# A change to a kernel

A Trainium2 kernel in Tile. Each change is traced through the code before it is run; then its result is given, and at the end why.

## The inputs

From the reference program:

~~~python
kernel_name = 'mk_cond_seq_d4_seqx_r4_36b2bd'
~~~

The reference program's inputs, by name, type and shape:

~~~text
x: float32 [64, 64, 256]
cond_256: float32 [64, 64]
L0_cond_norm_w: float32 [256, 64]
L0_cond_up_w: float32 [2048, 256]
L0_cond_down_w: float32 [256, 1024]
L1_cond_attn_gamma_w: float32 [256, 64]
L1_cond_attn_beta_w: float32 [256, 64]
L1_cond_W_q: float32 [256, 256]
L1_cond_W_k: float32 [256, 256]
L1_cond_W_v: float32 [256, 256]
L1_cond_W_o: float32 [256, 256]
L1_cond_attn_alpha_w: float32 [256, 64]
L1_cond_ffn_gamma_w: float32 [256, 64]
L1_cond_ffn_beta_w: float32 [256, 64]
L1_cond_gate_w: float32 [1024, 256]
L1_cond_hidden_w: float32 [1024, 256]
L1_cond_out_w: float32 [256, 1024]
L1_cond_out_b: float32 [256]
L1_cond_ffn_alpha_w: float32 [256, 64]
L2_cond_weight: float32 [256]
L2_cond_bias: float32 [256]
L2_cond_lin_w: float32 [256, 64]
L2_cond_lin_b: float32 [256]
L3_cond_Wd: float32 [128, 256]
L3_cond_bd: float32 [128]
L3_cond_Wu: float32 [256, 128]
L3_cond_bu: float32 [256]
L3_cond_Wdd: float32 [32768, 64]
L3_cond_bdd: float32 [32768]
L3_cond_Wdu: float32 [32768, 64]
L3_cond_bdu: float32 [32768]
~~~

## The kernel

This version passes the check below.

~~~python
from contextlib import ExitStack
import concourse.bass as bass
import concourse.tile as tile
from concourse import mybir
from concourse.masks import make_identity
from concourse._compat import with_exitstack
F32 = mybir.dt.float32
F32R = mybir.dt.float32r
BF16 = mybir.dt.bfloat16
AF = mybir.ActivationFunctionType
ALU = mybir.AluOpType
AX = mybir.AxisListType
PSUM = bass.MemoryType.PSUM
DRAM = bass.MemoryType.DRAM
P = 128
NB = 64
L = 64
D = 256
NTOK = NB * L
T = 512
NBLK = NTOK // T
BB = T // L
TT = T // P
FF = 1024
BN = 128
X1 = 5
MAGIC = 12582912.0
V_NORM, V_AG, V_AB, V_AA, V_FG, V_FB, V_FA, V_LIN = range(8)
@with_exitstack
def tile_kernel(ctx: ExitStack, tc, xT, x, condT, cw, upT, downT, qkvT, woT, ghT, outT_w,
                vecs, rows, g1, g2, gb, out):
    nc = tc.nc
    const = ctx.enter_context(tc.tile_pool(name="const", bufs=1))
    wts = ctx.enter_context(tc.tile_pool(name="wts", bufs=1))
    main = ctx.enter_context(tc.tile_pool(name="main", bufs=1))
    dram = ctx.enter_context(tc.tile_pool(name="dram", bufs=1, space=DRAM))
    x1d = dram.tile([NTOK, D], F32, name="x1d")
    x2d = dram.tile([NTOK, D], F32, name="x2d")
    alphad = dram.tile([3, NB, D], F32, name="alphad")
    s1d = dram.tile([2, NB, 128, BN], F32, name="s1d")
    s2d = dram.tile([2, NB, 64, D], F32, name="s2d")
    pools = {}
    side = ExitStack()
    pools["kv"] = side.enter_context(tc.tile_pool(name="kv", bufs=1, side="right"))
    phase = ExitStack()
    pools["a"] = phase.enter_context(tc.tile_pool(name="a", bufs=1))
    pools["ps"] = phase.enter_context(tc.tile_pool(name="psa", bufs=1, space=PSUM))
    pools["tags"] = dict(mm=8)
    uid = [0]
    def bank(tag):
        uid[0] += 1
        tags = pools["tags"]
        if tag not in tags:
            tag = "mm"
        return pools["ps"].tile([P, 512], F32, tag=tag, bufs=tags[tag], name=f"{tag}_{uid[0]}")
    def banks(tag, n):
        uid[0] += 1
        return pools["ps"].tile([P, n, 512], F32, tag=tag, bufs=pools["tags"][tag], name=f"{tag}_{uid[0]}")
    def block(name):
        return main.tile([P, TT, D], F32, tag="x1", bufs=X1, name=name)
    def tok(ap, i):
        return ap[i * T:(i + 1) * T, :].rearrange("(t p) d -> p t d", p=P)
    def mm3(out, l, r, first, last):
        nc.tensor.matmul(out, lhsT=l[0], rhs=r[0], start=first, stop=False)
        nc.tensor.matmul(out, lhsT=l[0], rhs=r[1], start=False, stop=False)
        nc.tensor.matmul(out, lhsT=l[1], rhs=r[0], start=False, stop=last)
    def b3(ap):
        return ap.rearrange("p (b l) -> p b l", l=L)
    ordered = ExitStack()
    ordered.enter_context(tc.manual_schedule(engines={mybir.EngineType.PE, mybir.EngineType.Activation, mybir.EngineType.DVE, mybir.EngineType.Pool}))
    ident = const.tile([P, P], F32, name="ident")
    make_identity(nc, ident)
    nhalf = const.tile([P, TT], F32, name="nhalf")
    nc.gpsimd.memset(nhalf, -0.5)
    ct = const.tile([P, NB], F32, name="ct")
    cwn = main.tile([64, D], F32, tag="st", bufs=2, name="cwn")
    nc.sync.dma_start(out=ct[0:64], in_=condT)
    nc.sync.dma_start(out=cwn, in_=cw[:, V_NORM, :])
    nc.sync.dma_start(out=ct[64:128], in_=condT)
    gl = pools["a"].tile([P, NB], F32, name="gl")
    cv = const.tile([P, 8, 2, NB], F32, name="cv")
    vc = const.tile([P, 7, 2], F32, name="vc")
    w2 = const.tile([P, 2], F32, name="w2")
    par = const.tile([P, 2], F32, name="par")
    def bc(v, c, i):
        return cv[:, v, c, i * BB:(i + 1) * BB].unsqueeze(2).broadcast_to([P, BB, L])
    def cond_vector(cwv):
        pb = bank("mm")
        for c in range(2):
            nc.tensor.matmul(pb[:, c * NB:(c + 1) * NB], lhsT=cwv[:, c * P:(c + 1) * P], rhs=ct[0:64],
                             start=True, stop=True)
        return pb[:, 0:2 * NB].rearrange("p (c b) -> p c b", c=2)
    def cond_norm():
        nc.vector.tensor_scalar(cv[:, V_NORM], cond_vector(cwn), 1.0, None, ALU.add)
        nc.vector.tensor_scalar(gl, ct, 0.1, None, ALU.mult)
    crest = {}
    def cond_load():
        nc.sync.dma_start(out=vc, in_=vecs)
        bo = crest["bo"] = main.tile([NB, D], F32, tag="xg", bufs=2, name="bo")
        nc.sync.dma_start(out=bo, in_=rows[0:1, :].broadcast_to([NB, D]))
        for v0 in (1, 5):
            n = min(4, 8 - v0)
            cwt = crest[v0] = main.tile([64, 4, D], F32, tag="x1", bufs=X1, name=f"cwt{v0}")
            nc.sync.dma_start(out=cwt[:, :n], in_=cw[:, v0:v0 + n, :])
    def cond_rest():
        part = const.tile([P, 1], mybir.dt.int32, name="part")
        nc.gpsimd.iota(part, pattern=[[0, 1]], base=0, channel_multiplier=1)
        pbit = const.tile([P, 1], mybir.dt.int32, name="pbit")
        nc.vector.tensor_scalar(pbit, part, 16, None, ALU.bitwise_and)
        pf = const.tile([P, 1], F32, name="pf")
        nc.vector.tensor_copy(pf, pbit)
        nc.vector.tensor_scalar(par[:, 1:2], pf, 1.0 / 16.0, None, ALU.mult)
        nc.vector.tensor_scalar(par[:, 0:1], pf, -1.0 / 16.0, 1.0, ALU.mult, ALU.add)
        nc.vector.tensor_tensor(w2, vc[:, 1, :], vc[:, 1, :], ALU.mult)
        bo = crest["bo"]
        al = main.tile([NB, 3, D], F32, tag="xn", bufs=1, name="al")
        for v0 in (1, 5):
            n = min(4, 8 - v0)
            cwt = crest[v0]
            for v in range(v0, v0 + n):
                src = cond_vector(cwt[:, v - v0])
                if v != V_LIN:
                    nc.vector.tensor_copy(cv[:, v], src)
                    continue
                th = main.tile([P, 2, NB], F32, tag="st", bufs=2, name="th")
                for c in range(2):
                    nc.scalar.activation(th[:, c], src[:, c], AF.Tanh, bias=vc[:, 3, c:c + 1])
                    nc.vector.tensor_scalar(th[:, c], th[:, c], vc[:, 2, c:c + 1], vc[:, 1, c:c + 1],
                                            ALU.add, ALU.mult)
                    nc.vector.tensor_scalar(cv[:, v, c], th[:, c], vc[:, 2, c:c + 1], None, ALU.add)
            for i, v in enumerate((V_AA, V_FA)):
                if v0 <= v < v0 + n:
                    pb = bank("mm")
                    nc.tensor.matmul(pb[:NB, :D], lhsT=ct[0:64], rhs=cwt[:, v - v0], start=True, stop=True)
                    nc.vector.tensor_copy(al[:, i], pb[:NB, :D])
        nc.vector.tensor_tensor(al[:, 2], al[:, 1], bo, ALU.mult)
        nc.gpsimd.dma_start(out=alphad.rearrange("v b d -> b v d"), in_=al)
    class Splitter:
        def __init__(self, *jobs):
            self.todo = [(hi, lo, src.rearrange("(c p) n -> p c n", p=P), c, slice(j, j + step))
                         for hi, lo, src, kc, n, step in jobs for c in range(kc) for j in range(0, n, step)]
            self.there = []
        def load(self):
            if self.todo:
                hi, lo, v, c, js = self.todo.pop(0)
                uid[0] += 1
                st = main.tile([P, 512], F32, tag="st", bufs=2, name=f"st{uid[0]}")[:, :js.stop - js.start]
                nc.sync.dma_start(out=st, in_=v[:, c, js])
                self.there.append((hi[:, c, js], lo[:, c, js], st))
        def turn(self):
            if self.there:
                hi, lo, st = self.there.pop(0)
                nc.scalar.copy(hi, st)
                nc.vector.tensor_tensor(lo, st, hi.bitcast(F32), ALU.subtract)
            self.load()
    def two(pool, name, kc, n):
        return [pool.tile([P, kc, n], F32R, name=f"{name}{k}") for k in range(2)]
    qkv = two(wts, "qkv", 2, 3 * D)
    wo = two(wts, "wo", 2, D)
    def rsqrt(ss, scale, eps, name, n=TT):
        ms = main.tile([P, TT], F32, tag="ms", bufs=2, name=f"ms_{name}")
        nc.gpsimd.tensor_scalar(ms[:, :n], ss, scale, eps, ALU.mult, ALU.add)
        rs = main.tile([P, TT], F32, tag="rs", bufs=2, name=f"rs_{name}")
        nc.gpsimd.tensor_tensor(rs[:, :n], ms[:, :n], nhalf[:, :n], ALU.pow)
        return rs
    def rms(xb, name):
        ss = main.tile([P, TT], F32, tag="ss", bufs=2, name=f"ss{name}")
        for t in range(TT):
            junk = main.tile([P, D], F32, tag="junk", bufs=1, name=f"junk{name}_{t}")
            nc.scalar.activation(junk, xb[:, t], AF.Square, accum_out=ss[:, t:t + 1])
        return rsqrt(ss, 1.0 / D, 1e-6, name)
    def parts(name):
        return [main.tile([P, 2, T], F32R, tag=k, bufs=2, name=f"{k}{name}") for k in ("xh", "xl")]
    def split(hl, c, xs, eng=None):
        nc.scalar.copy(hl[0][:, c], xs)
        (eng or nc.vector).tensor_tensor(hl[1][:, c], xs, hl[0][:, c].bitcast(F32), ALU.subtract)
    def norm_tm(xb, rs, name):
        xn = main.tile([P, TT, D], F32, tag="xn", bufs=1, name=f"xn{name}")
        for t in range(TT):
            nc.vector.tensor_scalar(xn[:, t], xb[:, t], rs[:, t:t + 1], None, ALU.mult)
        return xn, parts(name)
    def norm_turn(xn, hl, i, c, vg, vb):
        pt = bank("mm")
        for t in range(TT):
            nc.tensor.transpose(pt[:, t * P:(t + 1) * P], xn[:, t, c * P:(c + 1) * P], ident)
        uid[0] += 1
        xg = main.tile([P, T], F32, tag="xg", bufs=2, name=f"xg{uid[0]}")
        nc.vector.tensor_tensor(b3(xg), b3(pt), bc(vg, c, i), ALU.mult)
        nc.gpsimd.tensor_tensor(b3(xg), b3(xg), bc(vb, c, i), ALU.add)
        return lambda: split(hl, c, xg, nc.gpsimd)
    def norm_fm(*args):
        norm_turn(*args)()
    def load_rows(which, tag, i):
        at = pools["bc"].tile([P, TT, D], F32, tag=tag, bufs=1, name=f"rows{which}_{i}")
        for h in range(2):
            src = alphad[which, i * BB:(i + 1) * BB, :].rearrange("(t h) d -> h t d", h=2)[h:h + 1]
            nc.sync.dma_start(out=at[h * 64:(h + 1) * 64], in_=src.broadcast_to([64, TT, D]))
        return at
    GC = 512
    gen_left = [(g, sd, k) for g, sd in ((g1, s1d), (g2, s2d)) for k in range(16384 // (2 * GC))]
    gen_loaded, gen_made = [], []
    def gen_load():
        if gen_left:
            g, sd, k = gen_left.pop(0)
            ks = slice(k * 2 * GC, (k + 1) * 2 * GC)
            uid[0] += 1
            gt = pools["a"].tile([P, 2 * GC], F32, tag="gt", bufs=4, name=f"gt{uid[0]}")
            nc.sync.dma_start(out=gt, in_=g[:, ks])
            gen_loaded.append((gt, sd.rearrange("s b x y -> b s (x y)")[:, :, ks]))
    def gen_make():
        if gen_loaded:
            gt, dst = gen_loaded.pop(0)
            pb = [bank("gen") for _ in range(2)]
            for s, c in ((0, 0), (1, 1), (0, 1), (1, 0)):
                h = slice(s * 64, (s + 1) * 64)
                nc.tensor.matmul(pb[s][c * 64:(c + 1) * 64], lhsT=gl[h], rhs=gt[h, c * GC:(c + 1) * GC],
                                 start=True, stop=True, tile_position=(64 * s, 64 * c))
            gen_made.append((pb, dst))
    def gen_store():
        if gen_made:
            pb, dst = gen_made.pop(0)
            uid[0] += 1
            stg = pools["a"].tile([P, 2, GC], F32, tag="stg", bufs=2, name=f"stg{uid[0]}")
            for s in range(2):
                nc.scalar.copy(stg[:, s], pb[s])
            for c in range(2):
                nc.gpsimd.dma_start(out=dst[:, :, c * GC:(c + 1) * GC], in_=stg[c * 64:(c + 1) * 64])
    def l0(hooks):
        pool = pools["a"]
        up = two(pool, "up", 2, 2 * FF)
        wq = pool.tile([P, 8, D], BF16, name="wq")
        sa = const.tile([P, 2], F32, name="sa")
        sb = const.tile([P, 4], F32, name="sb")
        wm = sb[:, 1:2]
        blk, til = {}, {}
        ups = {}
        def load_up(j, queue):
            js = slice(j * 512, (j + 1) * 512)
            ups[j] = main.tile([P, 2, 512], F32, tag="x1", bufs=X1, name=f"upst{j}")
            queue.dma_start(out=ups[j], in_=upT.rearrange("(c p) n -> p c n", p=P)[:, :, js])
        def split_half(j, c):
            js = slice(j * 512, (j + 1) * 512)
            st = ups[j]
            nc.scalar.copy(up[0][:, c, js], st[:, c])
            (nc.vector if c == 0 else nc.gpsimd).tensor_tensor(up[1][:, c, js], st[:, c],
                                                              up[0][:, c, js].bitcast(F32), ALU.subtract)
        def ternary():
            dv = downT.rearrange("(f p) d -> p f d", p=P)
            ones = main.tile([P, P], F32, tag="junk", bufs=1, name="ones")
            nc.gpsimd.memset(ones, 1.0)
            wd = [block(f"wd{j}") for j in range(2)]
            for j in range(2):
                nc.sync.dma_start(out=wd[j], in_=dv[:, 4 * j:4 * j + 4, :])
                wj = main.tile([P, 4, D], F32, tag="xn", bufs=1, name=f"wj{j}")
                nc.scalar.activation(wj, wd[j], AF.Abs, accum_out=sa[:, j:j + 1])
            til["wd"] = wd
            til["ones"] = ones
        def ternary_rest():
            wd, ones = til.pop("wd"), til.pop("ones")
            nc.vector.tensor_tensor(sb[:, 0:1], sa[:, 0:1], sa[:, 1:2], ALU.add)
            pb = bank("mm")
            nc.tensor.matmul(pb[:, 0:1], lhsT=ones, rhs=sb[:, 0:1], start=True, stop=True)
            nc.vector.tensor_scalar(sb[:, 1:2], pb[:, 0:1], 1.0 / (FF * D), 1e-5, ALU.mult, ALU.max)
            nc.vector.reciprocal(sb[:, 2:3], sb[:, 1:2])
            for j in range(2):
                wj = main.tile([P, 4, D], F32, tag="xn", bufs=1, name=f"wk{j}")
                nc.vector.tensor_scalar(wj, wd[j], sb[:, 2:3], MAGIC, ALU.mult, ALU.add)
                nc.vector.tensor_scalar(wj, wj, -MAGIC, 1.0, ALU.add, ALU.min)
                nc.vector.tensor_scalar(wq[:, 4 * j:4 * j + 4, :], wj, -1.0, None, ALU.max)
        def prep_load(i):
            xf = pool.tile([P, 2, T], F32, tag="xf", bufs=1, name=f"xf{i}")
            nc.sync.dma_start(out=xf, in_=xT.rearrange("(c p) t -> p c t", p=P)[:, :, i * T:(i + 1) * T])
            xt = block(f"xt{i}")
            nc.sync.dma_start(out=xt, in_=tok(x, i))
            blk[i] = [xt, xf, parts(f"l0_{i}"), None]
        def prep_part(i, c):
            xf, hl = blk[i][1:3]
            xs = main.tile([P, T], F32, tag="xg", bufs=2, name=f"xs{i}_{c}")
            nc.vector.tensor_tensor(b3(xs), b3(xf[:, c]), bc(V_NORM, c, i), ALU.mult)
            split(hl, c, xs)
        def prep_scale(i):
            blk[i][1] = rms(blk[i][0], f"l0_{i}")
        def upper(n, ch, part=None):
            i, t = divmod(n, TT)
            xt, rs, (xh, xl), _ = blk[i]
            ts = slice(t * P, (t + 1) * P)
            if ch == 0 and part != "rest":
                til[n] = pool.tile([P, FF], F32, tag="h", bufs=2, name=f"h{n}")
            h = til[n]
            if part != "rest":
                til[n, ch] = pg, pv = bank("up"), bank("up")
                for dst, off in ((pg, FF), (pv, 0)):
                    o = slice(off + ch * 512, off + (ch + 1) * 512)
                    for c in range(2):
                        mm3(dst, (xh[:, c, ts], xl[:, c, ts]), (up[0][:, c, o], up[1][:, c, o]), c == 0, c == 1)
            if part == "products":
                return
            pg, pv = til.pop((n, ch))
            g = pool.tile([P, 512], F32, tag="g", bufs=2, name=f"g{n}_{ch}")
            nc.scalar.activation(g, pg, AF.Gelu, scale=rs[:, t:t + 1])
            nc.vector.scalar_tensor_tensor(h[:, ch * 512:(ch + 1) * 512], pv, rs[:, t:t + 1], g,
                                           ALU.mult, ALU.mult)
        def quant(n):
            h = til[n]
            am = pool.tile([P, 4], F32, tag="am", bufs=4, name=f"am{n}")
            nc.vector.tensor_reduce(am[:, 0:1], h, AX.X, ALU.max, apply_absolute_value=True)
            nc.vector.tensor_scalar(am[:, 1:2], am[:, 0:1], 1e-5, 1.0 / 127.0, ALU.max, ALU.mult)
            nc.vector.reciprocal(am[:, 2:3], am[:, 1:2])
            nc.vector.tensor_scalar(h, h, am[:, 2:3], MAGIC, ALU.mult, ALU.add)
            q = pool.tile([P, FF], BF16, tag="q", bufs=2, name=f"q{n}")
            nc.vector.tensor_scalar(q, h, -MAGIC, 127.0, ALU.add, ALU.min)
            qt = pool.tile([P, 8, P], BF16, tag="qt", bufs=3, name=f"qt{n}")
            nc.sync.dma_start_transpose(out=qt, in_=q)
            til[n] = (am, qt)
        def lower(n):
            i, t = divmod(n, TT)
            am, qt = til.pop(n)
            if t == 0:
                blk[i][3] = block(f"x1_{i}")
            xt, x1 = blk[i][0], blk[i][3]
            nc.vector.tensor_scalar(am[:, 3:4], am[:, 1:2], wm, None, ALU.mult)
            py = bank("mm")
            for f in range(8):
                nc.tensor.matmul(py[:, :D], lhsT=qt[:, f, :], rhs=wq[:, f, :], start=f == 0, stop=f == 7)
            nc.vector.scalar_tensor_tensor(x1[:, t], py[:, :D], am[:, 3:4], xt[:, t], ALU.mult, ALU.add)
            if t == TT - 1:
                nc.gpsimd.dma_start(out=tok(x1d, i), in_=x1)
                del blk[i]
        load_up(2, nc.scalar)
        load_up(0, nc.scalar)
        prep_load(0)
        load_up(3, nc.scalar)
        load_up(1, nc.sync)
        nc.scalar.activation(sa, nhalf[:, 0:2], AF.Gelu)
        cond_norm()
        for _ in range(2):
            gen_load()
        split_half(2, 0)
        prep_part(0, 0)
        split_half(2, 1)
        prep_part(0, 1)
        split_half(0, 0)
        split_half(0, 1)
        prep_scale(0)
        upper(0, 0, "products")
        upper(1, 0, "products")
        gen_make()
        gen_make()
        for j in (3, 1):
            for c in range(2):
                split_half(j, c)
        upper(0, 0, "rest")
        upper(1, 0, "rest")
        gen_store()
        ternary()
        gen_store()
        gen_load()
        gen_load()
        N = NBLK * TT
        for n in range(N + 2):
            if n < N:
                if n > 1:
                    upper(n, 0)
                if n % 2 == 0 and n > 0:
                    gen_make()
                    gen_make()
                    gen_load()
                    gen_load()
                    gen_store()
                    gen_store()
                upper(n, 1)
                if n == 0:
                    ternary_rest()
                if n % TT == 0 and n // TT + 1 < NBLK:
                    prep_load(n // TT + 1)
                if n % TT == 1 and n // TT + 1 < NBLK:
                    prep_part(n // TT + 1, 0)
                    prep_part(n // TT + 1, 1)
                if n % TT == 2 and n // TT + 1 < NBLK:
                    prep_scale(n // TT + 1)
                quant(n)
            for hook in hooks.get(n, ()):
                hook()
            if n >= 2:
                lower(n - 2)
    ablk, units = {}, {}
    def a_start(i):
        a_load(i)
        a_begin(i)
        a_scale(i)
    def a_load(i):
        x1 = block(f"ax1_{i}")
        nc.sync.dma_start(out=x1, in_=tok(x1d, i))
        ablk[i] = dict(x1=x1)
    def a_begin(i):
        ablk[i]["rs"] = rms(ablk[i]["x1"], f"a{i}")
    def a_scale(i):
        ablk[i]["n"] = norm_tm(ablk[i]["x1"], ablk[i]["rs"], f"a{i}")
    def a_norm(i, c):
        norm_fm(*ablk[i]["n"], i, c, V_AG, V_AB)
    def a_val(i, tp):
        kv, vx = pools["kv"], pools["vx"]
        xh, xl = ablk[i]["n"][1]
        pv = bank("mm")
        for u in range(2):
            ts = slice((2 * tp + u) * P, (2 * tp + u + 1) * P)
            for c in range(2):
                mm3(pv[:, u * D:(u + 1) * D], (xh[:, c, ts], xl[:, c, ts]),
                    (qkv[0][:, c, 2 * D:], qkv[1][:, c, 2 * D:]), c == 0, c == 1)
        for e in range(2):
            nc.scalar.copy(vx[:, 2 * tp:2 * tp + 2, e, :, e * 16:(e + 1) * 16],
                           pv.rearrange("p (u e h d) -> p u e h d", u=2, e=2, d=16)[:, :, e])
        if tp == 0:
            return
        vb = kv.tile([P, TT, 2, 8, 32], F32, tag="vb", bufs=2, name=f"vb{i}")
        for e in range(2):
            for h in range(2):
                nc.sync.dma_start(out=vb[e * 64:(e + 1) * 64, :, h], in_=vx[h * 64:(h + 1) * 64, :, e])
        ablk[i]["vb"] = vb
        ablk[i]["qf"] = kv.tile([P, 2, T], F32, tag="qf", bufs=2, name=f"qf{i}")
        ablk[i]["kb"] = kv.tile([P, 2, BB, 2, L], F32, tag="kb", bufs=2, name=f"kb{i}")
    def a_qk(i, m, which):
        xh, xl = ablk[i]["n"][1]
        dst = bank("mm")
        o = slice(which * D + m * P, which * D + (m + 1) * P)
        for c in range(2):
            mm3(dst, (qkv[0][:, c, o], qkv[1][:, c, o]), (xh[:, c], xl[:, c]), c == 0, c == 1)
        if which == 0:
            nc.scalar.copy(ablk[i]["qf"][:, m], dst)
        else:
            for e in range(2):
                nc.scalar.activation(ablk[i]["kb"][:, m, :, e, :], b3(dst), AF.Copy, scale=par[:, e:e + 1])
    def a_ahead(i, k):
        [lambda: a_norm(i, 0), lambda: a_norm(i, 1), lambda: a_val(i, 0), lambda: a_val(i, 1),
         lambda: a_qk(i, 0, 1), lambda: a_qk(i, 0, 0), lambda: a_qk(i, 1, 1), lambda: a_qk(i, 1, 0)][k]()
    def a_score(w):
        i, tp = w // 2, w % 2
        pool = pools["b"]
        qf, kb = ablk[i]["qf"], ablk[i]["kb"]
        pS = banks("S", 4)
        for u in range(2):
            for m in range(2):
                for j in range(4):
                    js = slice(32 * j, 32 * (j + 1))
                    for h in range(2):
                        b = 4 * tp + 2 * u + h
                        nc.tensor.matmul(pS[h * 64:(h + 1) * 64, j, (2 * u + m) * P:(2 * u + m + 1) * P],
                                         lhsT=qf[js, m, b * L:(b + 1) * L],
                                         rhs=kb[js, m, b].rearrange("p e l -> p (e l)"),
                                         start=True, stop=True, tile_position=(32 * j, 64 * h))
        units[w] = dict(pS=pS, ex=[], pts=[], mx=pool.tile([P, 2, 32], F32, tag="mx", bufs=2, name=f"mx{w}"))
    def a_shift(w, e):
        pool, U = pools["b"], units[w]
        sv = U["pS"][:, 2 * e:2 * e + 2].rearrange("p j (a l) -> p (j a) l", l=L)
        ms = U["mx"][:, 0, 16 * e:16 * e + 16]
        nc.vector.tensor_reduce(ms, sv, AX.X, ALU.max)
        ex = pool.tile([P, 16, L], F32, tag="ex2", bufs=2, name=f"ex{w}_{e}")
        nc.vector.tensor_tensor(ex, sv, ms.unsqueeze(2).broadcast_to([P, 16, L]), ALU.subtract)
        U["ex"].append(ex)
    def a_exp(w, e):
        ex = units[w]["ex"][e]
        nc.scalar.activation(ex, ex, AF.Exp, scale=0.25)
    def a_sum(w, e):
        pool, U = pools["b"], units[w]
        nc.vector.tensor_reduce(U["mx"][:, 1, 16 * e:16 * e + 16], U["ex"][e], AX.X, ALU.add)
    def a_recip(w):
        pool, U = pools["b"], units[w]
        rz = U["rz"] = pool.tile([P, 4, 4, 2], F32, tag="rz", bufs=2, name=f"rz{w}")
        nc.vector.reciprocal(rz, U["mx"][:, 1].rearrange("p (j a h) -> p a j h", j=4, h=2))
    def a_rows(w):
        rp = units[w]["rp"] = pools["b"].tile([P, 32, 16], F32, tag="rp", bufs=1, name=f"rp{w}")
        nc.scalar.copy(rp, units[w]["rz"].rearrange("p a j h -> p (a j h)").unsqueeze(2).broadcast_to([P, 32, 16]))
    def a_turn(w, e):
        U = units[w]
        pv = U["ex"][e].rearrange("p (b h) l -> p b (h l)", h=2)
        pt = pools["b"].tile([P, 2, 512], F32, tag="pts", bufs=2, name=f"pts{w}_{e}")
        for k in range(2):
            pT = bank("mm")
            for a in range(4):
                nc.tensor.transpose(pT[:, a * P:(a + 1) * P], pv[:, 4 * k + a], ident)
            if w % 2 == 1 and k == 1:
                nc.vector.tensor_copy(pt[:, k], pT)
            else:
                nc.scalar.copy(pt[:, k], pT)
        U["pts"].append(pt)
    def a_weigh(w):
        i, tp = w // 2, w % 2
        pool = pools["b"]
        U = units.pop(w)
        pts, rp = U["pts"], U["rp"]
        po, vb = bank("po"), ablk[i]["vb"]
        for u in range(2):
            for m in range(2):
                for h in range(2):
                    o = (2 * u + m) * P + h * 64
                    for j in range(4):
                        nc.tensor.matmul(po[32 * j:32 * (j + 1), o:o + 64],
                                         lhsT=vb[:, 2 * tp + u, h, 4 * m + j, :], rhs=pts[j // 2][:, j % 2, o:o + 64],
                                         start=True, stop=True, tile_position=(0, 32 * j))
        of = pool.tile([P, 512], F32, tag="of", bufs=1, name=f"of{w}")
        nc.scalar.copy(of, po)
        pr = bank("mm")
        for a in range(4):
            nc.tensor.transpose(pr[:, a * P:(a + 1) * P], rp[:, 8 * a:8 * a + 8].rearrange("p h d -> p (h d)"), ident)
        nc.vector.tensor_tensor(of, of, pr, ALU.mult)
        units[w, "f"] = of
    def a_parts(w):
        pool = pools["b"]
        of = units.pop((w, "f"))
        oh = pool.tile([P, 512], F32R, tag="oh", bufs=3, name=f"oh{w}")
        ol = pool.tile([P, 512], F32R, tag="ol", bufs=3, name=f"ol{w}")
        nc.scalar.copy(oh, of)
        (nc.vector if w == 2 * NBLK - 1 else nc.gpsimd).tensor_tensor(ol, of, oh.bitcast(F32), ALU.subtract)
        units[w, "o"] = (oh, ol)
    def a_project(w):
        i, tp = w // 2, w % 2
        oh, ol = (o.rearrange("p (u c q) -> p u c q", u=2, c=2) for o in units.pop((w, "o")))
        if tp == 0:
            ablk[i]["x2"] = block(f"ax2_{i}")
        x1, at, x2 = ablk[i]["x1"], ablk[i]["at"], ablk[i]["x2"]
        py = bank("mm")
        for u in range(2):
            for c in range(2):
                mm3(py[:, u * D:(u + 1) * D], (oh[:, u, c], ol[:, u, c]), (wo[0][:, c], wo[1][:, c]),
                    c == 0, c == 1)
        dst = x2[:, 2 * tp:2 * tp + 2]
        nc.vector.tensor_tensor(dst, py.rearrange("p (t d) -> p t d", d=D), at[:, 2 * tp:2 * tp + 2], ALU.mult)
        nc.gpsimd.tensor_tensor(dst, dst, x1[:, 2 * tp:2 * tp + 2], ALU.add)
        if tp == 1:
            nc.gpsimd.dma_start(out=tok(x2d, i), in_=x2)
            del ablk[i]
    fblk, fun = {}, {}
    def f_start(i):
        f_load(i)
        f_begin(i)
        f_scale(i)
    def f_load(i):
        x2 = block(f"fx2_{i}")
        nc.sync.dma_start(out=x2, in_=tok(x2d, i))
        fblk[i] = dict(x2=x2)
    def f_begin(i):
        fblk[i]["rs"] = rms(fblk[i]["x2"], f"f{i}")
    def f_scale(i):
        fblk[i]["n"] = norm_tm(fblk[i]["x2"], fblk[i]["rs"], f"f{i}")
    def f_norm(i, c):
        norm_fm(*fblk[i]["n"], i, c, V_FG, V_FB)
    def f_rows(i):
        fblk[i]["at"] = load_rows(1, "alpha", i)
        ab = load_rows(2, "ab", i)
        x2 = fblk[i]["x2"]
        for tp in range(TT // 2):
            s = slice(2 * tp, 2 * tp + 2)
            nc.gpsimd.tensor_tensor(x2[:, s], x2[:, s], ab[:, s], ALU.add)
    def f_products(n):
        i, f = divmod(n, 8)
        gh = pools["gh"]
        xh, xl = fblk[i]["n"][1]
        pg, pv = bank("gh"), bank("gh")
        for dst, off in ((pg, 0), (pv, FF)):
            o = slice(off + f * P, off + (f + 1) * P)
            for c in range(2):
                mm3(dst, (gh[0][:, c, o], gh[1][:, c, o]), (xh[:, c], xl[:, c]), c == 0, c == 1)
        return pg, pv
    def f_inner(n):
        pg, pv = f_products(n)
        sg = main.tile([P, T], F32, tag="st", bufs=2, name=f"sg{n}")
        nc.scalar.activation(sg, pg, AF.Silu)
        nc.vector.tensor_tensor(sg, pv, sg, ALU.mult)
        return sg
    def f_keep(n):
        pg, pv = f_products(n)
        nc.scalar.copy(room[n][:, 0], pg)
        nc.vector.tensor_copy(room[n][:, 1], pv)
    def f_kept(n):
        g, v = room[n][:, 0], room[n][:, 1]
        nc.scalar.activation(g, g, AF.Silu)
        nc.vector.tensor_tensor(g, v, g, ALU.mult)
        return g
    def f_parts(n, sg):
        pool = pools["b"]
        h_hi = pool.tile([P, T], F32R, tag="oh", bufs=3, name=f"hhi{n}")
        h_lo = pool.tile([P, T], F32R, tag="ol", bufs=3, name=f"hlo{n}")
        nc.scalar.copy(h_hi, sg)
        nc.vector.tensor_tensor(h_lo, sg, h_hi.bitcast(F32), ALU.subtract)
        fun[n] = (h_hi, h_lo)
    def f_outer(n):
        i, f = divmod(n, 8)
        h_hi, h_lo = fun.pop(n)
        wout = pools["wout"]
        if f == 0:
            fblk[i]["acc"] = [bank("acc") for _ in range(2)]
        acc = fblk[i]["acc"]
        for t in range(TT):
            ts = slice(t * P, (t + 1) * P)
            mm3(acc[t // 2][:, (t % 2) * D:(t % 2 + 1) * D], (h_hi[:, ts], h_lo[:, ts]),
                (wout[0][:, f], wout[1][:, f]), f == 0 and t % 2 == 0, f == 7 and t % 2 == 1)
    def f_residual(i):
        pool = pools["c"]
        B = fblk[i]
        x2, at = B["x2"], B["at"]
        x3 = block(f"x3_{i}")
        st = pool.tile([P, TT, 6], F32, tag="bst", bufs=2, name=f"bst{i}")
        mv = pool.tile([P, TT, 2], F32, tag="bmv", bufs=2, name=f"bmv{i}")
        for tp in range(TT // 2):
            s = slice(2 * tp, 2 * tp + 2)
            nc.vector.tensor_tensor(x3[:, s], B["acc"][tp].rearrange("p (t d) -> p t d", d=D), at[:, s], ALU.mult)
        for tp in range(TT // 2):
            s = slice(2 * tp, 2 * tp + 2)
            nc.vector.tensor_tensor(x3[:, s], x3[:, s], x2[:, s], ALU.add)
            for t in (2 * tp, 2 * tp + 1):
                nc.vector.bn_stats(st[:, t], x3[:, t])
                nc.vector.bn_aggr(mv[:, t], st[:, t])
        rs = rsqrt(mv[:, :, 1], 1.0, 1e-5, f"ln{i}")
        for t in range(TT):
            nc.vector.tensor_scalar(x3[:, t], x3[:, t], mv[:, t, 0:1], rs[:, t:t + 1], ALU.subtract, ALU.mult)
        fblk[i] = dict(x3=x3)
    def f_weights(i):
        pool = pools["c"]
        fblk[i]["wd"], fblk[i]["wu"] = [], []
        for k in range(2):
            bs = slice(i * BB + 4 * k, i * BB + 4 * k + 4)
            wd = pool.tile([P, 4, 2, BN], F32, tag="wd", bufs=4, name=f"wd{i}_{k}")
            for c in range(2):
                nc.sync.dma_start(out=wd[:, :, c, :], in_=s1d[c, bs].rearrange("b d n -> d b n"))
            wu = pool.tile([P, 4, D], F32, tag="wu", bufs=4, name=f"wu{i}_{k}")
            for s in range(2):
                nc.sync.dma_start(out=wu[s * 64:(s + 1) * 64], in_=s2d[s, bs].rearrange("b n d -> n b d"))
            bias = pools["bias"]
            for w, row in ((wd.rearrange("p b c n -> p b (c n)"), bias[:, 0]), (wu, bias[:, 1])):
                nc.gpsimd.tensor_tensor(w, w, row.unsqueeze(1).broadcast_to([P, 4, D]), ALU.add)
            fblk[i]["wd"].append(wd)
            fblk[i]["wu"].append(wu)
    def f_adapt(i, c):
        B = fblk[i]
        if c == 0:
            B["x4"] = pools["c"].tile([P, 2, T], F32, tag="x4", bufs=2, name=f"x4_{i}")
        pt = bank("mm")
        for t in range(TT):
            nc.tensor.transpose(pt[:, t * P:(t + 1) * P], B["x3"][:, t, c * P:(c + 1) * P], ident)
        nc.vector.scalar_tensor_tensor(b3(B["x4"][:, c]), b3(pt), w2[:, c:c + 1], bc(V_LIN, c, i),
                                       ALU.mult, ALU.add)
    def f_down(i):
        B = fblk[i]
        pd = bank("mm")
        for b in range(BB):
            bl = slice(b * L, (b + 1) * L)
            for c in range(2):
                for s in range(2):
                    nc.tensor.matmul(pd[s * 64:(s + 1) * 64, bl], lhsT=B["wd"][b // 4][:, b % 4, c, s * 64:(s + 1) * 64],
                                     rhs=B["x4"][:, c, bl], start=c == 0, stop=c == 1, tile_position=(0, 64 * s))
        B["dn"] = pools["c"].tile([P, T], F32, tag="dn", bufs=1, name=f"dn{i}")
        nc.scalar.activation(B["dn"], pd, AF.Relu, bias=vc[:, 5, 0:1])
    def f_up(i):
        B = fblk.pop(i)
        yo = pools["c"].tile([P, 2, T], F32, tag="yo", bufs=1, name=f"yo{i}")
        for c in range(2):
            pu = bank("mm")
            for b in range(BB):
                bl = slice(b * L, (b + 1) * L)
                for s in range(2):
                    o = c * P + s * 64
                    nc.tensor.matmul(pu[s * 64:(s + 1) * 64, bl], lhsT=B["wu"][b // 4][:, b % 4, o:o + 64],
                                     rhs=B["dn"][:, bl], start=True, stop=True, tile_position=(0, 64 * s))
            nc.vector.scalar_tensor_tensor(yo[:, c], pu, vc[:, 4, c:c + 1], B["x4"][:, c], ALU.add, ALU.add)
            nc.sync.dma_start(out=out[c * P:(c + 1) * P, i * T:(i + 1) * T], in_=yo[:, c])
    def f_last(i):
        pool = pools["c"]
        B = fblk.pop(i)
        x2, at = B["x2"], B["at"]
        x3 = block(f"x3_{i}")
        H = T // 2
        st = pool.tile([P, TT, 6], F32, tag="bst", bufs=2, name=f"bst{i}")
        mv = pool.tile([P, TT, 2], F32, tag="bmv", bufs=2, name=f"bmv{i}")
        x4 = pool.tile([P, 2, T], F32, tag="x4", bufs=2, name=f"x4_{i}")
        rss = []
        for k in range(2):
            s = slice(2 * k, 2 * k + 2)
            nc.vector.tensor_tensor(x3[:, s], B["acc"][k].rearrange("p (t d) -> p t d", d=D), at[:, s], ALU.mult)
            nc.vector.tensor_tensor(x3[:, s], x3[:, s], x2[:, s], ALU.add)
            for t in (2 * k, 2 * k + 1):
                nc.vector.bn_stats(st[:, t], x3[:, t])
                nc.vector.bn_aggr(mv[:, t], st[:, t])
            rss.append(rsqrt(mv[:, s, 1], 1.0, 1e-5, f"ln{i}_{k}", 2))
        f_down(i - 1)
        f_up(i - 1)
        dn = pool.tile([P, T], F32, tag="dn", bufs=1, name=f"dn{i}")
        yo = pool.tile([P, 2, T], F32, tag="yo", bufs=1, name=f"yo{i}")
        for k in range(2):
            hs = slice(k * H, (k + 1) * H)
            for u in range(2):
                t = 2 * k + u
                nc.vector.tensor_scalar(x3[:, t], x3[:, t], mv[:, t, 0:1], rss[k][:, u:u + 1], ALU.subtract, ALU.mult)
            pt = bank("gh")
            for c in range(2):
                for u in range(2):
                    nc.tensor.transpose(pt[:, c * H + u * P:c * H + (u + 1) * P],
                                        x3[:, 2 * k + u, c * P:(c + 1) * P], ident)
            for c in range(2):
                nc.vector.scalar_tensor_tensor(
                    b3(x4[:, c, hs]), b3(pt[:, c * H:(c + 1) * H]), w2[:, c:c + 1],
                    cv[:, V_LIN, c, i * BB + 4 * k:i * BB + 4 * k + 4].unsqueeze(2).broadcast_to([P, 4, L]),
                    ALU.mult, ALU.add)
        for k in range(2):
            hs = slice(k * H, (k + 1) * H)
            pd = bank("mm")
            for b in range(4):
                bl = slice((4 * k + b) * L, (4 * k + b + 1) * L)
                for c in range(2):
                    for s in range(2):
                        nc.tensor.matmul(pd[s * 64:(s + 1) * 64, b * L:(b + 1) * L],
                                         lhsT=B["wd"][k][:, b, c, s * 64:(s + 1) * 64], rhs=x4[:, c, bl],
                                         start=c == 0, stop=c == 1, tile_position=(0, 64 * s))
            nc.scalar.activation(dn[:, hs], pd[:, :H], AF.Relu, bias=vc[:, 5, 0:1])
            pu = bank("gh")
            for b in range(4):
                bl = slice((4 * k + b) * L, (4 * k + b + 1) * L)
                for c in range(2):
                    for s in range(2):
                        o = c * P + s * 64
                        nc.tensor.matmul(pu[s * 64:(s + 1) * 64, c * H + b * L:c * H + (b + 1) * L],
                                         lhsT=B["wu"][k][:, b, o:o + 64], rhs=dn[:, bl],
                                         start=True, stop=True, tile_position=(0, 64 * s))
            for c in range(2):
                nc.vector.scalar_tensor_tensor(yo[:, c, hs], pu[:, c * H:(c + 1) * H], vc[:, 4, c:c + 1],
                                               x4[:, c, hs], ALU.add, ALU.add)
                nc.sync.dma_start(out=out[c * P:(c + 1) * P, i * T + k * H:i * T + (k + 1) * H], in_=yo[:, c, hs])
    vx = pools["vx"] = pools["kv"].tile([P, TT, 2, 8, 32], F32, name="vx")
    nc.gpsimd.memset(vx, 0.0)
    splits = Splitter((qkv[0], qkv[1], qkvT, 2, 3 * D, 256), (wo[0], wo[1], woT, 2, D, 256))
    hooks = {3: [cond_load], 4: [cond_rest], 7: [splits.load]}
    for n in range(8, 16):
        hooks[n] = [splits.turn]
    last = NBLK * TT
    hooks[last - 7] = [lambda: a_load(0)]
    hooks[last - 6] = [lambda: a_begin(0)]
    hooks[last - 5] = [lambda: a_scale(0), lambda: a_load(1)]
    hooks[last - 4] = [lambda: a_norm(0, 0), lambda: a_begin(1)]
    hooks[last - 3] = [lambda: a_norm(0, 1)]
    hooks[last - 2] = [lambda: a_scale(1)]
    hooks[last - 1] = [lambda: a_load(2), lambda: a_ahead(0, 2), lambda: a_ahead(0, 3), lambda: a_ahead(0, 4)]
    hooks[last] = [lambda: a_begin(2), lambda: a_norm(1, 0), lambda: a_ahead(0, 5), lambda: a_norm(1, 1), lambda: a_ahead(0, 6), lambda: a_scale(2), lambda: a_ahead(0, 7)]
    l0(hooks)
    phase.close()
    fw = ctx.enter_context(tc.tile_pool(name="fw", bufs=1, reuse_waits="tile"))
    pools["b"] = pools["bc"] = ctx.enter_context(tc.tile_pool(name="b", bufs=1, reuse_waits="tile"))
    phase = ExitStack()
    pools["ps"] = phase.enter_context(tc.tile_pool(name="psb", bufs=1, space=PSUM, reuse_waits="tile"))
    pools["tags"] = dict(S=1, mm=4)
    pools["gh"] = two(fw, "gh", 2, 2 * FF)
    pools["wout"] = two(fw, "wout", 8, D)
    splits = Splitter((*pools["gh"], ghT, 2, 2 * FF, 512), (*pools["wout"], outT_w, 8, D, 256))
    splits.load()
    N = NBLK * 8
    W = 2 * NBLK
    def rooms():
        kv = pools["kv"]
        k0 = kv.tile([P, 2, 2, T], F32, tag="kb", bufs=2, name="keep0")
        k1 = kv.tile([P, 2, T], F32, tag="qf", bufs=2, name="keep1")
        return [k0[:, 0], k0[:, 1], k1]
    def a_norm_turn(i, c):
        if i < NBLK:
            return norm_turn(*ablk[i]["n"], i, c, V_AG, V_AB)
        return norm_turn(*fblk[0]["n"], 0, c, V_FG, V_FB)
    late = []
    for w in range(W):
        i, tp = divmod(w, 2)
        todo = [lambda k=k: a_ahead(i + 1, k) for k in ((2, 3, 4) if tp == 0 else (5, 6, 7))]
        if i + 1 == NBLK:
            if tp == 0:
                room = rooms()
            todo = [lambda: f_keep(0), lambda: f_keep(1)] if tp == 0 else [lambda: f_keep(2), lambda: a_turn(w, 0)]
            todo.append(lambda: None)
        a_score(w)
        a_shift(w, 0)
        if w > 0:
            a_weigh(w - 1)
        a_shift(w, 1)
        if tp == 1:
            ablk[i]["at"] = load_rows(0, "alpha", i)
            if i + 3 < NBLK:
                a_load(i + 3)
            elif i + 3 == NBLK:
                f_load(0)
        if tp == 0 and w > 0:
            if i + 2 < NBLK:
                a_scale(i + 2)
            elif i + 2 == NBLK:
                f_scale(0)
        a_exp(w, 0)
        if w > 0:
            a_parts(w - 1)
        todo[0]()
        a_sum(w, 0)
        todo[1]()
        a_exp(w, 1)
        todo[2]()
        for rest in late:
            rest()
        late = []
        if tp == 0 and i + 2 <= NBLK:
            late = [a_norm_turn(i + 2, c) for c in range(2)]
        a_sum(w, 1)
        if w > 0:
            a_project(w - 1)
        a_recip(w)
        if 1 <= w < 14:
            splits.turn()
            if w % 4 == 0:
                splits.turn()
        if w < W - 1:
            a_turn(w, 0)
            a_turn(w, 1)
            a_rows(w)
        if tp == 1:
            if i + 3 < NBLK:
                a_begin(i + 3)
            elif i + 3 == NBLK:
                f_begin(0)
    phase.close()
    pools["ps"] = ctx.enter_context(tc.tile_pool(name="psc", bufs=1, space=PSUM, reuse_waits="tile"))
    pools["tags"] = dict(gh=4, mm=2, acc=2)
    a_turn(W - 1, 1)
    a_rows(W - 1)
    s0 = f_kept(0)
    f_parts(0, s0)
    s1 = f_kept(1)
    f_parts(1, s1)
    s3 = f_inner(3)
    a_weigh(W - 1)
    s2 = f_kept(2)
    a_parts(W - 1)
    f_outer(0)
    f_outer(1)
    f_parts(2, s2)
    f_parts(3, s3)
    a_project(W - 1)
    f_rows(0)
    f_start(1)
    s4 = f_inner(4)
    f_outer(2)
    f_parts(4, s4)
    f_outer(3)
    ordered.close()
    side.close()
    pools["c"] = ctx.enter_context(tc.tile_pool(name="c", bufs=1, side="right", reuse_waits="tile"))
    bias = pools["bias"] = pools["c"].tile([P, 2, D], F32, name="bias")
    gbt = main.tile([P, 4, D], F32, tag="xn", bufs=1, name="gbt")
    nc.sync.dma_start(out=gbt, in_=gb)
    for k in range(2):
        nc.vector.scalar_tensor_tensor(bias[:, k], gbt[:, 2 * k + 1], 0.1, gbt[:, 2 * k], ALU.mult, ALU.add)
    for n in range(5, N + 2):
        i, f = divmod(n, 8)
        if n < N:
            f_parts(n, f_inner(n))
        if n == N:
            f_weights(NBLK - 1)
        if n > 5:
            f_outer(n - 2)
        if f == 1 and 0 < i < NBLK:
            f_residual(i - 1)
            f_weights(i - 1)
        if i == NBLK:
            continue
        if f == 3:
            f_rows(i)
            if i + 1 < NBLK:
                f_start(i + 1)
        if i + 1 < NBLK and f in (5, 6):
            f_norm(i + 1, f - 5)
        if i > 0:
            if f in (4, 5):
                f_adapt(i - 1, f - 4)
            if f == 6 and i + 1 < NBLK:
                f_down(i - 1)
            if f == 7 and i + 1 < NBLK:
                f_up(i - 1)
    f_last(NBLK - 1)
def kernel(x, cond_256, L0_cond_norm_w, L0_cond_up_w, L0_cond_down_w, L1_cond_attn_gamma_w,
           L1_cond_attn_beta_w, L1_cond_W_q, L1_cond_W_k, L1_cond_W_v, L1_cond_W_o,
           L1_cond_attn_alpha_w, L1_cond_ffn_gamma_w, L1_cond_ffn_beta_w, L1_cond_gate_w,
           L1_cond_hidden_w, L1_cond_out_w, L1_cond_out_b, L1_cond_ffn_alpha_w, L2_cond_weight,
           L2_cond_bias, L2_cond_lin_w, L2_cond_lin_b, L3_cond_Wd, L3_cond_bd, L3_cond_Wu,
           L3_cond_bu, L3_cond_Wdd, L3_cond_bdd, L3_cond_Wdu, L3_cond_bdu):
    import numpy as np
    import concourse.bacc as bacc
    from concourse.bass_utils import run_bass_kernel_spmd
    def col(v):
        v = np.asarray(v)
        if v.shape[0] == P:
            return np.stack([v, v], axis=1)
        return v.reshape(2, P).T
    xa = np.asarray(x).reshape(NTOK, D)
    cws = [L0_cond_norm_w, L1_cond_attn_gamma_w, L1_cond_attn_beta_w, L1_cond_attn_alpha_w,
           L1_cond_ffn_gamma_w, L1_cond_ffn_beta_w, L1_cond_ffn_alpha_w, L2_cond_lin_w]
    wv = np.asarray(L1_cond_W_v).reshape(8, 2, 16, D).transpose(1, 0, 2, 3).reshape(D, D)
    qkvT = np.concatenate([np.asarray(L1_cond_W_q).T, np.asarray(L1_cond_W_k).T, wv.T], axis=1)
    ghT = np.concatenate([np.asarray(L1_cond_gate_w).T, np.asarray(L1_cond_hidden_w).T], axis=1)
    vecs = np.stack([col(v) for v in (L1_cond_out_b, L2_cond_weight, L2_cond_bias, L2_cond_lin_b,
                                      L3_cond_bu, L3_cond_bd, L3_cond_bu)], axis=1)
    def gmat(w, n0, n1):
        wt = np.asarray(w).reshape(n0, n1, 64).transpose(2, 1, 0).reshape(64, 2, n0 * n1 // 2)
        return wt.transpose(1, 0, 2).reshape(P, n0 * n1 // 2)
    down = [np.asarray(b).reshape(BN, 2, P).transpose(2, 1, 0).reshape(P, D) for b in (L3_cond_Wd, L3_cond_bdd)]
    upw = [np.asarray(b).reshape(D, BN).T for b in (L3_cond_Wu, L3_cond_bdu)]
    arrays = {
        "xT": xa.T, "x": xa, "condT": np.asarray(cond_256).T,
        "cw": np.stack([np.asarray(w).T for w in cws], axis=1),
        "upT": np.asarray(L0_cond_up_w).T, "downT": np.asarray(L0_cond_down_w).T,
        "qkvT": qkvT, "woT": np.asarray(L1_cond_W_o).T, "ghT": ghT,
        "outT_w": np.asarray(L1_cond_out_w).T, "vecs": vecs,
        "rows": np.asarray(L1_cond_out_b).reshape(1, D),
        "g1": gmat(L3_cond_Wdd, BN, D), "g2": gmat(L3_cond_Wdu, D, BN),
        "gb": np.stack(down + upw, axis=1),
    }
    arrays = {k: np.ascontiguousarray(v) for k, v in arrays.items()}
    nc = bacc.Bacc("TRN2", target_bir_lowering=False, num_devices=1)
    args = {k: nc.dram_tensor(f"in_{k}", v.shape, mybir.dt.from_np(v.dtype), kind="ExternalInput").ap()
            for k, v in arrays.items()}
    args["out"] = nc.dram_tensor("out_y", (D, NTOK), F32, kind="ExternalOutput").ap()
    with tile.TileContext(nc) as tc:
        tile_kernel(tc, **args)
    r = run_bass_kernel_spmd(nc, [{f"in_{k}": v for k, v in arrays.items()}], core_ids=[0])
    got = r.results[0]["out_y"]
    return np.ascontiguousarray(np.asarray(got).T.reshape(NB, L, D))
~~~

## The check

Each version is built for the chip and then run in the instruction-level simulator with its race detector on. The run must end, and the outputs must be finite and agree with the reference within bounds. A version can fail by a data race, a semaphore race, a deadlock, NaN or inf, wrong values, a read of memory that it has not written, or a refusal by the build. The simulator fills memory that was never written with NaN and refuses most reads of bytes that still belong to an earlier tile. Tile gives a tile its slot at its first write; tiles of one tag take their slots in the order in which the code first writes them, while other ready work may be reordered; a deadlock over slots is found when the kernel is built.

## Change 1, to the kernel above

~~~diff
--- before.py
+++ after.py
@@ -76,7 +76,6 @@
     cwn = main.tile([64, D], F32, tag="st", bufs=2, name="cwn")
     nc.sync.dma_start(out=ct[0:64], in_=condT)
     nc.sync.dma_start(out=cwn, in_=cw[:, V_NORM, :])
-    nc.sync.dma_start(out=ct[64:128], in_=condT)
     gl = pools["a"].tile([P, NB], F32, name="gl")
     cv = const.tile([P, 8, 2, NB], F32, name="cv")
     vc = const.tile([P, 7, 2], F32, name="vc")
@@ -92,6 +91,8 @@
         return pb[:, 0:2 * NB].rearrange("p (c b) -> p c b", c=2)
     def cond_norm():
         nc.vector.tensor_scalar(cv[:, V_NORM], cond_vector(cwn), 1.0, None, ALU.add)
+    def gen_begin():
+        nc.sync.dma_start(out=ct[64:128], in_=condT)
         nc.vector.tensor_scalar(gl, ct, 0.1, None, ALU.mult)
     crest = {}
     def cond_load():
@@ -244,17 +245,17 @@
             nc.scalar.copy(up[0][:, c, js], st[:, c])
             (nc.vector if c == 0 else nc.gpsimd).tensor_tensor(up[1][:, c, js], st[:, c],
                                                               up[0][:, c, js].bitcast(F32), ALU.subtract)
+        def ternary_load():
+            wd = pools["kv"].tile([P, 8, D], F32, tag="kb", bufs=2, name="wd")
+            til["wd"] = [wd[:, 4 * j:4 * j + 4] for j in range(2)]
+            til["ones"] = pool.tile([P, P], F32, name="ones")
+            nc.gpsimd.memset(til["ones"], 1.0)
+            for j in range(2):
+                nc.sync.dma_start(out=til["wd"][j], in_=downT.rearrange("(f p) d -> p f d", p=P)[:, 4 * j:4 * j + 4, :])
         def ternary():
-            dv = downT.rearrange("(f p) d -> p f d", p=P)
-            ones = main.tile([P, P], F32, tag="junk", bufs=1, name="ones")
-            nc.gpsimd.memset(ones, 1.0)
-            wd = [block(f"wd{j}") for j in range(2)]
             for j in range(2):
-                nc.sync.dma_start(out=wd[j], in_=dv[:, 4 * j:4 * j + 4, :])
                 wj = main.tile([P, 4, D], F32, tag="xn", bufs=1, name=f"wj{j}")
-                nc.scalar.activation(wj, wd[j], AF.Abs, accum_out=sa[:, j:j + 1])
-            til["wd"] = wd
-            til["ones"] = ones
+                nc.scalar.activation(wj, til["wd"][j], AF.Abs, accum_out=sa[:, j:j + 1])
         def ternary_rest():
             wd, ones = til.pop("wd"), til.pop("ones")
             nc.vector.tensor_tensor(sb[:, 0:1], sa[:, 0:1], sa[:, 1:2], ALU.add)
@@ -273,11 +274,16 @@
             xt = block(f"xt{i}")
             nc.sync.dma_start(out=xt, in_=tok(x, i))
             blk[i] = [xt, xf, parts(f"l0_{i}"), None]
-        def prep_part(i, c):
+        def prep_parts(i):
             xf, hl = blk[i][1:3]
-            xs = main.tile([P, T], F32, tag="xg", bufs=2, name=f"xs{i}_{c}")
-            nc.vector.tensor_tensor(b3(xs), b3(xf[:, c]), bc(V_NORM, c, i), ALU.mult)
-            split(hl, c, xs)
+            xss = []
+            for c in range(2):
+                xs = main.tile([P, T], F32, tag="xg", bufs=2, name=f"xs{i}_{c}")
+                nc.vector.tensor_tensor(b3(xs), b3(xf[:, c]), bc(V_NORM, c, i), ALU.mult)
+                xss.append(xs)
+            for c in range(2):
+                split(hl, c, xss[c])
+                yield
         def prep_scale(i):
             blk[i][1] = rms(blk[i][0], f"l0_{i}")
         def upper(n, ch, part=None):
@@ -329,17 +335,16 @@
         load_up(2, nc.scalar)
         load_up(0, nc.scalar)
         prep_load(0)
-        load_up(3, nc.scalar)
+        for _ in range(2):
+            gen_load()
+        load_up(3, nc.sync)
         load_up(1, nc.sync)
         nc.scalar.activation(sa, nhalf[:, 0:2], AF.Gelu)
         cond_norm()
-        for _ in range(2):
-            gen_load()
+        gen_begin()
         split_half(2, 0)
-        prep_part(0, 0)
-        split_half(2, 1)
-        prep_part(0, 1)
-        split_half(0, 0)
+        for c, _ in enumerate(prep_parts(0)):
+            split_half((2, 0)[c], 1 - c)
         split_half(0, 1)
         prep_scale(0)
         upper(0, 0, "products")
@@ -352,7 +357,6 @@
         upper(0, 0, "rest")
         upper(1, 0, "rest")
         gen_store()
-        ternary()
         gen_store()
         gen_load()
         gen_load()
@@ -370,18 +374,24 @@
                     gen_store()
                 upper(n, 1)
                 if n == 0:
+                    ternary_load()
+                if n == 1:
+                    ternary()
+                if n == 2:
                     ternary_rest()
                 if n % TT == 0 and n // TT + 1 < NBLK:
                     prep_load(n // TT + 1)
                 if n % TT == 1 and n // TT + 1 < NBLK:
-                    prep_part(n // TT + 1, 0)
-                    prep_part(n // TT + 1, 1)
+                    for _ in prep_parts(n // TT + 1):
+                        pass
                 if n % TT == 2 and n // TT + 1 < NBLK:
                     prep_scale(n // TT + 1)
                 quant(n)
             for hook in hooks.get(n, ()):
                 hook()
-            if n >= 2:
+            if n == 3:
+                lower(0)
+            if n >= 3:
                 lower(n - 2)
     ablk, units = {}, {}
     def a_start(i):
~~~

### Trace

1. The diff, hunk by hunk.
 - The load of `ct[64:128]` leaves the head, and a new `gen_begin` holds it with the write of `gl`.
 - `ternary` is divided. `ternary_load` puts `wd` into pool `kv`, tag `kb` (bufs=2), and `ones` into pool `a` instead of tag `junk`. `ternary` keeps the Abs sums.
 - `prep_part` becomes the generator `prep_parts` (tags `xg`, `xh`, `xl`).
 - At the start, two `gen_load` calls move up, `load_up(3)` goes to the sync queue, `gen_begin` follows `cond_norm`, and the splits run around the generator.
 - The early `ternary()` call goes.
 - In the loop, `ternary_load` runs at n=0, `ternary` at n=1 and `ternary_rest` at n=2. `lower(0)` moves from n=2 to n=3. This touches tags `x1`, `qt`, `am`, `xn` and `mm`.

2. `ct` and `gl`. Does anything read the upper half before its DMA? `cond_vector` reads only `ct[0:64]`, and the first full read is `tensor_scalar(gl, ct, 0.1, ...)`, after the DMA in the same function. Tile derives that wait from the access. `gl` is first used by `gen_make`, later in the code. The sync loads ahead of this DMA are `xf`, `xt0`, two `gt`, `upst3` and `upst1`. They take fresh slots (x1: upst2, upst0, xt0, upst3, upst1 make five of five; gt two of four), so none waits on DVE. The operand order is settled.

3. Generator, i=0. `enumerate` advances once: xs0_0 and xs0_1 are written and c=0 is split. The body then runs `split_half((2,0)[0], 1)`, i.e. half (2,1). The second advance splits c=1, and the body runs `split_half(0, 0)`. With `split_half(2, 0)` before and `split_half(0, 1)` after, all four quarters of groups 2 and 0 exist before `upper(0, 0, "products")`, which reads offsets FF and 0, that is j=2 and j=0. Groups 3 and 1 follow in their own loop.
 `blk[i][1:3]` is read at the first advance, before `prep_scale` replaces entry 1 with `rs`. In the loop, `for _ in prep_parts(...)` drains the generator at n%4==1 and `prep_scale` comes at n%4==2.

4. Tag `xg`, two slots, now both held at once by one block. Does a third tile sit between? At n=1 the two tiles of block 0 have been read. `bo` is first written at n=3 and last read in `cond_rest` at n=4, before xs2_0 and xs2_1 at n=5. The last pair is block 7 at n=25, and `a_norm(0,0)` first uses the tag at n=28. Each pair's readers precede the next pair on the same DVE and ACT orders, so this tag does not block.

5. `wd`. Its size is 8*256*4 = 8192 bytes, and `kb` is 2*8*2*64*4 = 8192. The two DMAs write rows 0..3 and 4..7 of dim 1, disjoint and together complete. Readers are the Abs activations at n=1 and the `tensor_scalar` at n=2 (`wd[j]` is the [P,4,D] slice). `kb0` is written from n=31 and takes the other slot; `kb1` takes the slot of `wd` after its release. `keep0` only changes parity. Reuse is waited for by the slot release.
 `ones` is filled by a gpsimd memset into SBUF, legal there, before the matmul of n=2. `sa` is overwritten by both accumulations before `sb[:, 0:1]` reads it. The `xn` sequence wj0, wj1, wk0, wk1, then `al` at n=4 is consistent with one slot.

6. Space, in padded bytes per partition during `l0`. const: 512+32+256+4096+64+32+32+96+32+32 = 5184. wts: 12288+4096 = 16384. main: 20480+4096+4096+4096+192+1024+16384 = 50368. kv: 8192+16384+8192+16384 = 49152. a: 256+16384+8192+32768+4096+4096+8192+4096+128+4096+6144 = 88448, plus 512 for `ones` = 88960. The sum is 210048. The Trainium skill's SBUF page gives about 208 KiB usable, leaving about 2,800 bytes. The space suffices.

7. The delayed `lower(0)`. Indices: n=3 runs `lower(0)` and `lower(1)`, n=4 runs `lower(2)`, and n=33 runs `lower(31)`; each of 32 tiles runs once. `wm` and `wq` are written at n=2, before the first use.
 Tag `am` has four slots: am0..am3 at n=0..3 fill them, and am4 at n=4 follows `lower(0)`.

8. Tag `qt` has three slots: qt0, qt1, qt2, and then `quant(3)` wants a fourth before `lower(0)` in code order. Does that deadlock? The first write of qt3 is `nc.sync.dma_start_transpose`, and SP is not among the engines of `manual_schedule` (PE, Activation, DVE, Pool). The transpose waits for the release of qt0, which is PE's `lower(0)`. PE before that has `upper(3, 0)` and `upper(3, 1)`, which need only ACT and DVE evacuations. DVE before that has `quant(3)`, whose q3 needs only q1, released by transpose 1. Nothing on those queues ahead of `lower(0)` reads qt3; its reader is `lower(3)` at n=5. No cycle forms. At n=4, qt4 takes the slot of qt1, already read by `lower(1)`.

9. Tag `x1`, five slots, new order: the five first tiles, then xt1 (n=0), cwt1, cwt5 (n=3 hook), x1_0 (n=3), xt2 (n=4). The `upst` tiles are all split before the loop. At n=3, xt0, xt1, cwt1, cwt5 and x1_0 are live: exactly five. x1_0 must follow cwt1 and cwt5, whose slots are already free; even if their loads queue behind the qt3 transpose on SP, that transpose needs only the PE matmuls of `lower(0)`, not the DVE write of x1_0. xt2 needs cwt1, released by `cond_rest` at n=4, whose inputs do not include xt2. xt2's reader is `prep_scale(2)` at n=6, so the wait resolves.

10. PSUM. All tags fall to `mm` with eight banks. Before the loop `upper(0)`, `upper(1)` and two `gen_make` hold 4+4 = 8, the `cond_norm` bank having been evacuated; the rests and stores free them. The `ones` bank moves to n=2, after `upper(2,1)` and both `gen_store` calls, and is read by DVE straight after. Two `lower` banks in a row at n=3 are each evacuated by DVE. No bank waits on later work.

11. The riskiest new access is the transpose into qt3 before `lower(0)` releases qt0. It closes because it is on `nc.sync`, outside the ordered engines, and no instruction ahead of `lower(0)` needs it. No fault was found elsewhere; the forecast is a pass, with remaining doubt on the thin space margin and the slot pressure at n=3.

Verdict before the run: it passes the check (chance of passing: 89 in 100).

### Result

The version passed the check.

## Why change 1 passed

A near version deadlocked:

~~~text
DeadlockException: Deadlock detected!
Tile xf2_540 (needed by I-541, InstDMACopy from kernel.py::272) is waiting for a slot of tag 'xf' of pool 'a' (bufs=1); all of that tag's slots are held by xf1_256.
Tile cwt5_454 (needed by I-455, InstDMACopy from kernel.py::105) is waiting for a slot of tag 'x1' of pool 'main' (bufs=5); all of that tag's slots are held by cwt1_452, wd0_250, wd1_251, xt0_115, xt1_258.
Tile xs1_1_294 (needed by I-295, InstTensorTensor from kernel.py::281) is waiting for a slot of tag 'xg' of pool 'main' (bufs=2); all of that tag's slots are held by ones_252, xs1_0_292.
[cut]
~~~

From that version to this one:

~~~diff
--- before.py
+++ after.py
@@ -247,6 +247,7 @@
                                                               up[0][:, c, js].bitcast(F32), ALU.subtract)
         def ternary_load():
-            til["wd"] = [block(f"wd{j}") for j in range(2)]
-            til["ones"] = main.tile([P, P], F32, tag="xg", bufs=2, name="ones")
+            wd = pools["kv"].tile([P, 8, D], F32, tag="kb", bufs=2, name="wd")
+            til["wd"] = [wd[:, 4 * j:4 * j + 4] for j in range(2)]
+            til["ones"] = pool.tile([P, P], F32, name="ones")
             nc.gpsimd.memset(til["ones"], 1.0)
             for j in range(2):
~~~

The slots of tag `xg` were the easiest to break. `prep_parts` now writes `xs1_0` and `xs1_1` before either is split, so at n=1 it needs both `xg` slots. In this version `ones` is `pool.tile([P, P], F32, name="ones")`, outside that tag, and `wd` takes a `kb` slot of `kv`, unused until n=31.

The near version kept `ones` in `xg`. Its message says `xs1_1` waits while `ones_252` and `xs1_0_292` hold both slots. `ones` is released only after the matmul of `ternary_rest` at n=2, whose right operand `sb[:, 0:1]` is a DVE add. That add stands behind the write of `xs1_1` in DVE's scheduled order, and the split that releases `xs1_0` also follows that write. Hence the cycle. `xf2` waits for `xf1`, whose second half only the blocked multiply reads: a consequence.

The message also shows the old `wd0` and `wd1` holding two of five `x1` slots with `xt0`, `xt1` and `cwt1`, so `cwt5` waits. Their last readers are the `tensor_scalar` calls of `ternary_rest`, behind the same blocked write on DVE, so this wait too is a consequence. With the blocks in `kb`, both condition loads and `x1_0` fit without waiting for `ternary_rest`. The rule comes from the code's bufs and `manual_schedule` and from the message.

On a chip. No chip run of this version is shown, and a pass in the simulator leaves that open.

The trace in hindsight. The forecast was right. Steps 4, 5 and 9 decided it: the `xg` pair fits, `wd` and `ones` sit elsewhere, and `x1` holds exactly five at n=3. Step 2 is incomplete: "The sync loads ahead of this DMA are" six tiles; `ct[0:64]` and `cwn` also precede it, both into fresh slots, so its conclusion stands. The space total recounts to 210048 bytes, leaving about 2,800. The pass settles the doubts over that margin and over `qt3`, which takes the third-back slot before `lower(0)` in code order. Step 11 ranked `qt3` as riskiest; the near run shows the build refusing on `xg`, with the `x1` wait following from it.

To carry over. When a change makes a helper write two tiles of a two-slot tag before reading either, check that no longer-lived tile of that tag is released only by work behind those writes on an ordered engine.
